# A change to a kernel

A Trainium2 kernel in Tile. Each change is traced through the code before it is run; then its result is given, and at the end why.

## The inputs

From the reference program:

~~~python
kernel_name = 'mk_conv_preact_d4_conv_nchw256_f1c7cb'
~~~

The reference program's inputs, by name, type and shape:

~~~text
x: float32 [4, 256, 56, 56]
L0_conv_reduce_w: float32 [64, 256]
L0_conv_reduce_b: float32 [64]
L0_conv_span_w: float32 [784, 64]
L0_conv_span_b: float32 [784]
L1_conv_w1: float32 [256, 256, 3, 3]
L1_conv_g1: float32 [256]
L1_conv_b1: float32 [256]
L1_conv_rm1: float32 [256]
L1_conv_rv1: float32 [256]
L1_conv_w2: float32 [256, 256, 3, 3]
L1_conv_g2: float32 [256]
L1_conv_b2: float32 [256]
L1_conv_rm2: float32 [256]
L1_conv_rv2: float32 [256]
L2_conv_w1: float32 [64, 256]
L2_conv_bn1_gamma: float32 [64]
L2_conv_bn1_beta: float32 [64]
L2_conv_bn1_mean: float32 [64]
L2_conv_bn1_var: float32 [64]
L2_conv_w2: float32 [784, 64]
L2_conv_b2: float32 [784]
L2_conv_bn2_gamma: float32 [256]
L2_conv_bn2_beta: float32 [256]
L2_conv_bn2_mean: float32 [256]
L2_conv_bn2_var: float32 [256]
L3_conv_W: float32 [256, 256]
L3_conv_b: float32 [256]
~~~

## The kernel

This version passes the check below. Parts that the changes do not touch are left out, as marked.

~~~python
from contextlib import ExitStack
import numpy as np
import concourse.bass as bass
import concourse.tile as tile
from concourse import mybir
from concourse._compat import with_exitstack
from concourse.masks import make_identity
F32 = mybir.dt.float32
AF = mybir.ActivationFunctionType
ALU = mybir.AluOpType
PSUM = bass.MemoryType.PSUM
DRAM = bass.MemoryType.DRAM
P = 128
B, C, H, W = 4, 256, 56, 56
NB = C // P
HW = H * W
PAD = 3
HP, WP = H + 2 * PAD, W + 2 * PAD
R = 64
G, GC = 16, 16
GB = P // GC
KK = 7
CR = 8
NCHUNK = H // CR
GN_EPS = 1e-5
BN_EPS = 1e-5
TY, TX = 3, 8
QY, QX = TY + KK - 1, TX + KK - 1
Q = QY * QX
NTY, NTX = -(-H // TY), W // TX
# ... lines 31 to 41 left out
WT, WPOS = W // 4, 6
CV_ROWS = 20
C1_ROWS = [(0, 20), (20, 38), (38, 56)]
C2_ROWS = [(0, 16), (16, 36), (36, 56)]
ST_ROWS = 4
(L1_G1, L1_B1, L1_M1, L1_V1, L1_G2, L1_B2, L1_M2, L1_V2, L2_G, L2_B, L2_M, L2_V, L3_B) = range(13)
(L0_RB, L2_G1, L2_B1, L2_M1, L2_V1) = range(5)
def run(g):
    for _ in g:
        pass
# ... lines 52 to 71 left out
):
    nc = tc.nc
    const = ctx.enter_context(tc.tile_pool(name="const", bufs=1))
    small = ctx.enter_context(tc.tile_pool(name="small", bufs=3))
# ... lines 76 to 113 left out
    bn = {}
    def batch_norms():
# ... lines 116 to 124 left out
        s1, t1 = bn_fold("bn1", by_channel, L1_G1, L1_B1, L1_M1, L1_V1, NB)
        s2, t2 = bn_fold("bn2", by_channel, L1_G2, L1_B2, L1_M2, L1_V2, NB)
# ... lines 127 to 133 left out
        bn.update(par=par_of, s1=s1, t1=t1, s2=s2, t2=t2, s3=s3, t3=t3, s4=s4_of, t4=t4)
    norm_sb = const.tile([P, 4, B, 2, NB], F32, name="norm_sb")
    norms = [[[norm_sb[:, i, b, k, :] for k in range(2)] for b in range(B)] for i in range(4)]
    def new_sums(n, pool, bufs=2):
        return pool.tile([P, n, 6], F32, name="st", bufs=bufs)
    def norm_steps(st, one_bank, layer, b, cb):
        rstd, shift = (t[:, cb : cb + 1] for t in norms[layer][b])
        mv = small.tile([P, 2], F32, name="mv")
        nc.vector.bn_aggr(mv, st)
        yield
        ps = one_bank()
        nc.tensor.matmul(ps[:, 0:1], gavg_sb, mv[:, 0:1], start=True, stop=True)
        yield
        gm = small.tile([P, 1], F32, name="gm")
        nc.vector.tensor_copy(gm, ps[:, 0:1])
        d = small.tile([P, 1], F32, name="d")
        nc.vector.tensor_sub(d, mv[:, 0:1], gm)
        nc.vector.tensor_mul(d, d, d)
        nc.vector.tensor_add(d, d, mv[:, 1:2])
        yield
        ps = one_bank()
        nc.tensor.matmul(ps[:, 0:1], gavg_sb, d, start=True, stop=True)
        yield
        rsqrt_eps(rstd, ps[:, 0:1], GN_EPS)
        yield
        nc.vector.scalar_tensor_tensor(shift, gm, -1.0, rstd, ALU.mult, ALU.mult)
        yield
    def mark():
        return len(nc.cur_bb.bb.instructions)
    def in_order(since):
        last = {}
        for i in nc.cur_bb.bb.instructions[since:]:
            if i.engine in last:
                tc.add_manual_dep(
                    i,
                    last[i.engine].name,
                    mybir.DependencyInfo(mybir.DependencyClass.NoSync, mybir.DependencyReason.DATA),
                    reason="program order",
                )
            last[i.engine] = i
    def field(t):
        return t[:, ZF : ZF + KK * QX].rearrange("p (y x) -> p y x", x=QX)[:, :, :KK]
    def involution_layer(layer, xin, xout, red, span, sb):
        with ExitStack() as es:
            wpool = es.enter_context(tc.tile_pool(name="iw", bufs=1))
            big = es.enter_context(tc.tile_pool(name="ibig", bufs=1))
            work = es.enter_context(tc.tile_pool(name="iwork", bufs=2))
            banks = es.enter_context(tc.tile_pool(name="banks", bufs=4, space=PSUM))
            def two_banks():
                return banks.tile([P, 2, 512], F32, name="ps")
            def one_bank():
                return two_banks()[:, 0, :]
            xs_of = {}
            def load(b, cb, parts=1):
                t = big.tile([P, HW], F32, name="xs", bufs=3)
                xs_of[b, cb] = t
                n = NCHUNK // parts
                for j in range(0, NCHUNK, n):
                    at = slice(j * CR * W, min(j + n, NCHUNK) * CR * W)
                    nc.sync.dma_start(t[:, at], xin[b][cb][:, at])
# ... lines 194 to 200 left out
            def make_tables(z_sb, zb_sb, span, sb, scratch, eng):
# ... lines 202 to 229 left out
                pair = two_banks()
# ... lines 231 to 246 left out
            def sums(b, cb):
# ... lines 248 to 252 left out
            sums_of = {}
            units = [(b, cb) for b in range(B) for cb in range(NB)]
            columns = [(b, cb, tx) for b, cb in units for tx in range(NTX)]
# ... lines 256 to 258 left out
            def next_strip():
# ... lines 260 to 262 left out
                rstd, shift = (t[:, cb : cb + 1] for t in norms[layer][b])
                st = strip_sb
                strips.append(st)
                lo, hi = max(0, tx * TX - PAD), min(W, tx * TX + TX + PAD)
                at = lo - (tx * TX - PAD)
# ... lines 268 to 280 left out
            def next_windows():
# ... lines 282 to 286 left out
                ps = two_banks().rearrange("p i n -> p (i n)")
# ... lines 288 to 291 left out
                for j in range(1, TY):
                    cut = TY * QX * j
                    at = window(j)
                    nc.sync.dma_start(xw[: Q - cut, at : at + n, :], xw[cut:Q, 0:n, :])
                    eng = nc.sync if layer == 2 or j == 1 else nc.gpsimd
                    eng.dma_start(xw[Q - cut : Q, at : at + n, :], xw[:cut, 1 : 1 + n, :])
            h_of = {}
            def bottleneck(b):
                rstd, shift = norms[layer][b]
# ... lines 301 to 307 left out
                ps = one_bank()
# ... lines 309 to 322 left out
                for j in range(NH):
                    rows = min(ROWS_H, H - j * ROWS_H)
                    ps = one_bank()
# ... lines 326 to 342 left out
            def tap_matrices(b, cb, hooks):
                hp = h_of[b]
                kt = big.tile([Q, GB, TP // PB, NT, PB], F32, name="kt")
                for n in range(GB // 2 * TP // PB):
                    gp, pb = divmod(n, TP // PB)
                    ps = two_banks()
# ... lines 349 to 360 left out
                    if n % 4 == 1:
                        for i in range(2):
                            for k in range(PB):
                                nc.scalar.activation(
# ... lines 365 to 367 left out
                                    bias=zb_sb[:, cb * GB + g0 + i, p0 + k : p0 + k + 1],
# ... lines 369 to 381 left out
            def apply(b, cb, kt, tx, xw):
                img = xs_of[b, cb].rearrange("p (h w) -> p h w", w=W)
                y0 = 0
                for ng, tys, nty, rows in O_PARTS:
                    pair = two_banks()
# ... lines 387 to 403 left out
                    part = un.rearrange("p (i n) -> p i n", i=nb)
# ... lines 405 to 433 left out
            def gx_tile():
                return work.tile([P, CR * W], F32, name="gx", bufs=3)
# ... lines 436 to 439 left out
                    xs_of[None] = big.tile([P, HW], F32, name="xs", bufs=3)
                return xs_of[None][:, at : at + n]
            def channel_mean(b, cb):
                xs = xs_of[b, cb]
                rstd, shift = norms[3][b]
                if cb == 0:
                    first_of[b] = small.tile([P, NB], F32, name="first")
# ... lines 447 to 460 left out
                ps = one_bank()
                pair = two_banks()
                for j in range(4):
                    at = slice(32 * j, 32 * j + 32)
                    nc.tensor.matmul(ps[at, 0:1], by[1], one, start=True, stop=True)
                for j in range(NCHUNK):
                    at = slice(32 * (j % 4), 32 * (j % 4) + 32)
                    nc.tensor.matmul(
                        pair[at, j // 4, : CR * W], by[0], xs[:, j * CR * W : (j + 1) * CR * W], start=True, stop=True
                    )
                add = small.tile([P, 1], F32, name="add")
                nc.vector.tensor_copy(add, ps[:, 0:1])
                for k in range(2):
                    n = min(4, NCHUNK - 4 * k)
                    ms = dead(b, cb, (2 * cb + k) * CR * W, CR * W)
                    nc.scalar.activation(
                        ms[: 32 * n], pair[: 32 * n, k, : CR * W], AF.Identity, bias=add[: 32 * n]
                    )
                    nc.sync.dma_start(m_dram[b][cb][4 * k : 4 * k + n], ms[0 : 32 * n : 32])
                nc.sync.dma_start(m2_of[cb], m_dram[b][cb].rearrange("j (r w) -> (j r) w", w=W))
                yield
            def gate_factors(b):
                w3_sb = [dead(b, 1, 4 * CR * W + ci * C, C) for ci in range(NB)]
                for ci in range(NB):
                    nc.sync.dma_start(w3_sb[ci], w3[ci * P : (ci + 1) * P])
                cf = small.tile([P, NB], F32, name="cf")
                cf_of[b] = cf
                yield
                for co in range(NB):
                    ps = one_bank()
                    for ci in range(NB):
                        nc.tensor.matmul(
                            ps[:, 0:1],
                            w3_sb[ci][:, co * P : (co + 1) * P],
                            first_of[b][:, ci : ci + 1],
                            start=(ci == 0),
                            stop=(ci == NB - 1),
                        )
                    nc.scalar.activation(
                        cf[:, co : co + 1], ps[:, 0:1], AF.Sigmoid, bias=cp[:, co, L3_B : L3_B + 1]
                    )
                yield
                ps = one_bank()
                for i in range(2):
                    at = slice(i * R, i * R + W)
                    for cb in range(NB):
                        nc.tensor.matmul(
                            ps[at, :H],
                            m2_of[cb],
                            cs_sb[:, i * H : (i + 1) * H],
# ... lines 511 to 513 left out
                yield
                for i in range(2):
                    at = slice(i * R, i * R + W)
                    nc.vector.tensor_copy(half[at], ps[at, :H])
                yield
                ps = one_bank()
                nc.tensor.matmul(ps[:H, :W], half, cs2_sb, start=True, stop=True)
                scale = small.tile([P, NB], F32, name="gscale")
                bias = small.tile([P, NB], F32, name="gbias")
                nc.vector.tensor_mul(scale, cf, norms[3][b][0])
                nc.vector.tensor_scalar_add(scale, scale, 1.0)
                nc.vector.tensor_mul(bias, cf, norms[3][b][1])
                gate_of[b] = scale, bias
                yield
                sf = small.tile([H, W], F32, name="sf", bufs=1)
                nc.vector.tensor_copy(sf, ps[:H, :W])
                nc.sync.dma_start(sf_dram[b].rearrange("j (r w) -> (j r) w", w=W), sf)
                yield
            sf_of, gate_of = {}, {}
            def gate_chunk(b, j, cb):
                rstd, shift = norms[3][b]
                at = slice(j * CR * W, (j + 1) * CR * W)
                if cb == 0:
                    sf_of[b] = work.tile([P, CR * W], F32, name="sfb", bufs=2)
                    nc.gpsimd.dma_start(sf_of[b], sf_dram[b][j : j + 1].to_broadcast([P, CR * W]))
                sf = sf_of[b]
                xs = gx_tile()
                nc.gpsimd.dma_start(xs, xout[b][cb][:, at])
                yield
                xn = work.tile([P, CR * W], F32, name="gn", bufs=1)
                nc.gpsimd.tensor_scalar(
                    xn, xs, rstd[:, cb : cb + 1], shift[:, cb : cb + 1], ALU.mult, ALU.add
                )
                scale, bias = (t[:, cb : cb + 1] for t in gate_of[b])
                nc.gpsimd.tensor_scalar(xs, xs, scale, bias, ALU.mult, ALU.add)
                nc.gpsimd.tensor_tensor(xn, xn, sf, ALU.mult)
                nc.gpsimd.tensor_tensor(xs, xs, xn, ALU.add)
                nc.gpsimd.dma_start(ov[b, cb][:, at], xs)
                yield
            def last_gates(b):
                rstd, shift = norms[3][b]
                for j in range(NCHUNK):
                    at = slice(j * CR * W, (j + 1) * CR * W)
                    sf = one_bank()[:, : CR * W]
# ... lines 558 to 566 left out
                    for cb in range(NB):
                        xs = xs_of[b, cb][:, at]
                        xn = gx_tile()
                        nc.scalar.activation(
                            xn, xs, AF.Identity, bias=shift[:, cb : cb + 1], scale=rstd[:, cb : cb + 1]
                        )
                        nc.vector.scalar_tensor_tensor(xn, sf, cf_of[b][:, cb : cb + 1], xn, ALU.add, ALU.mult)
                        eng = nc.vector if cb == 1 else nc.gpsimd
                        eng.tensor_tensor(xs, xs, xn, ALU.add)
                        (nc.sync if cb == 1 else nc.gpsimd).dma_start(ov[b, cb][:, at], xs)
            def step(g):
                return lambda: next(g, None)
            def place(hooks, g, at):
                for n in at:
                    hooks.setdefault(n, []).append(step(g))
            def norm_of(layer, b, cb, st):
                return norm_steps(st, one_bank, layer, b, cb)
            hooks0 = {}
            if layer == 0:
                for cb in range(NB):
                    run(sums(0, cb))
                    run(norm_of(0, 0, cb, sums_of[0, cb]))
                scratch = big.tile([P, HW], F32, name="xs", bufs=3)
                run(bottleneck(0))
                run(make_tables(z_sb, zb_sb, span, sb, scratch, nc.scalar))
                batch_norms()
                n0 = NB * KK * KK * GB + KK * KK + ZN
                z2 = scratch[:, n0 : n0 + G // 2 * ZN].rearrange("p (g z) -> p g z", g=G // 2)
                n0 += G // 2 * ZN
                zb2 = scratch[:Q, n0 : n0 + G * TP].rearrange("p (g t) -> p g t", g=G)
                tables2 = make_tables(z2, zb2, span2, sb2, scratch, nc.sync)
# ... lines 598 to 600 left out
                since = mark()
                place(hooks0, tables2, (3, 14, 21))
                hooks0.setdefault(22, []).append(save)
            else:
                since = mark()
                nc.scalar.dma_start(z_sb, z2_dram)
                nc.scalar.dma_start(zb_sb, zb2_dram)
                run(bottleneck(0))
            next_strip()
            for i in range(NXW):
                hooks0.setdefault(2 + 5 * i, []).extend((next_windows, next_strip))
            def last_column(sums):
                return lambda: sums(NTX - 1)
            def load_step(b, cb):
                return lambda: load(b, cb)
            chunks, begun = [], [0, 0]
            def advance(i):
                def go():
                    if begun[i] < len(chunks):
                        next(chunks[begun[i]], None)
# ... lines 621 to 624 left out
            for u, (b, cb) in enumerate(units):
                hooks = hooks0 if u == 0 else {}
                if prev is not None:
                    pb, pc, st, last_sums = prev
                    hooks.setdefault(1, []).append(last_column(last_sums))
                    place(hooks, norm_of(layer + 1, pb, pc, st), (2, 6, 7, 11, 12, 13))
                    if layer == 2:
                        place(hooks, channel_mean(pb, pc), (13, 17))
                        if pc == 1:
                            place(hooks, gate_factors(pb), (17, 24, 27, 28, 30, 31))
                    if layer == 2 and cb == 1 and b > 0:
                        for n in (16, 22, 28):
                            hooks.setdefault(n, []).extend((next_gate, next_load))
                if b + 1 < B:
                    n = (23 if u == 0 else 16) if layer == 0 else (26, 21)[cb]
                    hooks.setdefault(n, []).append(load_step(b + 1, cb))
                if layer == 0 and cb == 1 and b + 1 < B:
                    place(hooks, norm_of(0, b + 1, 0, sums_of[b + 1, 0]), (15, 19, 20, 24, 25, 26))
                kt = tap_matrices(b, cb, hooks)
                early = [[] for _ in range(NTX)]
                late = [[] for _ in range(NTX)]
                if b + 1 < B:
                    if layer == 0:
                        g = sums(b + 1, cb)
                        if cb == 0:
                            for tx in range(NTX):
                                late[tx].append(step(g))
                        else:
                            late[0] += [step(g)] * 4
                            late[1] += [step(g)] * 4
                            def norm_last():
                                yield from norm_of(0, b + 1, 1, sums_of[b + 1, 1])
                            g = norm_last()
                            late[1].append(step(g))
                            late[2] += [step(g)] * 2
                            late[3] += [step(g)] * 3
                            g = bottleneck(b + 1)
                            late[3].append(step(g))
                            late[4] += [step(g)] * 4
                            late[5] += [step(g)] * 3
                            early[6] += [step(g)] * 2
                    elif cb == 1:
                        g = bottleneck(b + 1)
                        late[0].append(step(g))
                        late[1] += [step(g)] * 2
                        for tx in range(2, 6):
                            late[tx].append(step(g))
                        early[6] += [step(g)] * 2
# ... lines 673 to 675 left out
                        late[1] += [next_load, next_load]
                    for tx in range(2, NTX) if cb == 0 else range(NTX - 1):
                        late[tx] += [next_gate, next_load]
                st = new_sums(NTX, work, 3)
                img = xs_of[b, cb].rearrange("p (h w) -> p h w", w=W)
                def column_sums(tx, st=st, img=img):
                    nc.vector.bn_stats(st[:, tx, :], img[:, :, tx * TX : (tx + 1) * TX])
                for tx in range(NTX):
                    for f in early[tx]:
                        f()
                    apply(b, cb, kt, tx, xws[u * NTX + tx])
                    next_windows()
                    next_strip()
                    if tx > 0:
                        column_sums(tx - 1)
                    for f in late[tx]:
                        f()
                if layer == 0 or b + 1 < B:
                    (nc.gpsimd if layer == 0 else nc.sync).dma_start(xout[b][cb], xs_of[b, cb])
                prev = b, cb, st, column_sums
            b, cb, st, last_sums = prev
            last_sums(NTX - 1)
            run(norm_of(layer + 1, b, cb, st))
            if layer == 2:
                factors = gate_factors(b)
                run(channel_mean(b, cb))
                for _ in range(4):
                    next(factors)
                last_gates(b)
            in_order(since)
    def conv_layer(xin, xout):
# ... lines 707 to 742 stand in the diff
            ph2 = wpool.tile([P, 4, NB, H + 2, WT + 1], F32, name="ph2")
            nc.gpsimd.memset(ph2[:, 0, :, :, 0:1], 0.0)
            nc.gpsimd.memset(ph2[:, 1, :, :, WT : WT + 1], 0.0)
# ... lines 746 to 902 stand in the diff
def _layout(inputs):
    f = {k: np.asarray(v) for k, v in inputs.items()}
    def span(w):
        w = w.reshape(NB, GB, KK * KK, R).transpose(0, 3, 2, 1)
        return w.reshape(NB * R, KK * KK, GB)
    def span_bias(b):
        return np.repeat(b.reshape(G, KK * KK), GC, axis=0)
    def conv(w):
        return w.transpose(1, 2, 3, 0).reshape(C, 9, C)
    cpar = [f[f"L1_conv_{n}"] for n in ("g1", "b1", "rm1", "rv1", "g2", "b2", "rm2", "rv2")]
    cpar += [f[f"L2_conv_bn2_{n}"] for n in ("gamma", "beta", "mean", "var")]
    cpar += [f["L3_conv_b"]]
    rpar = [f["L0_conv_reduce_b"]]
    rpar += [f[f"L2_conv_bn1_{n}"] for n in ("gamma", "beta", "mean", "var")]
    n = np.arange(H)
    angle = 2.0 * np.pi * ((n[:, None] * n[None, :]) % H) / H
    cos, sin = np.cos(angle), np.sin(angle)
    cs2 = np.zeros((P, W))
    cs2[:W] = cos
    cs2[R : R + W] = -sin
    arrays = {
        "x": f["x"],
        "red0": f["L0_conv_reduce_w"].T,
        "red2": f["L2_conv_w1"].T,
        "span0": span(f["L0_conv_span_w"]),
        "span2": span(f["L2_conv_w2"]),
        "sb0": span_bias(f["L0_conv_span_b"]),
        "sb2": span_bias(f["L2_conv_b2"]),
        "wc1": conv(f["L1_conv_w1"]),
        "wc2": conv(f["L1_conv_w2"]),
# ... lines 933 to 939 left out
    return {k: np.ascontiguousarray(v) for k, v in arrays.items()}
def kernel(**inputs):
    import concourse.bacc as _bacc
    from concourse.bass_utils import run_bass_kernel_spmd as _run
    nc = _bacc.Bacc("TRN2", target_bir_lowering=False, num_devices=1)
    arrays, args = {}, []
    for name, a in _layout(inputs).items():
        arrays[f"in_{name}_dram"] = a
        args.append(
            nc.dram_tensor(f"in_{name}_dram", a.shape, mybir.dt.from_np(a.dtype), kind="ExternalInput").ap()
        )
    args.append(nc.dram_tensor("out_0_dram", (B, C, H, W), F32, kind="ExternalOutput").ap())
# ... lines 952 to 955 left out
~~~

## The check

Each version is built for the chip and then run in the instruction-level simulator with its race detector on. The run must end, and the outputs must be finite and agree with the reference within bounds. A version can fail by a data race, a semaphore race, a deadlock, NaN or inf, wrong values, a read of memory that it has not written, or a refusal by the build. The simulator fills memory that was never written with NaN and refuses most reads of bytes that still belong to an earlier tile. Tile gives a tile its slot at its first write; tiles of one tag take their slots in the order in which the code first writes them, while other ready work may be reordered; a deadlock over slots is found when the kernel is built.

## Change 1, to the kernel above

~~~diff
--- before.py
+++ after.py
@@ -707,36 +707,44 @@
         with ExitStack() as es:
             wpool = es.enter_context(tc.tile_pool(name="cw", bufs=1))
             work = es.enter_context(tc.tile_pool(name="cwork", bufs=2))
-            mm_ps = es.enter_context(tc.tile_pool(name="cmm_ps", bufs=6, space=PSUM))
-            gn_ps = es.enter_context(tc.tile_pool(name="cgn_ps", bufs=2, space=PSUM))
+            mm_ps = es.enter_context(tc.tile_pool(name="cmm_ps", bufs=8, space=PSUM))
             def one_bank():
-                return gn_ps.tile([P, 512], F32, name="gn")
-            xb_of = {}
-            def load(b):
-                xb_of[b] = work.tile([P, NB, HW], F32, name="xb", bufs=1)
-                y0 = 0
-                for _, y1 in C1_ROWS:
-                    y1 = min(H, y1 + 1)
-                    for cb in range(NB):
-                        nc.sync.dma_start(xb_of[b][:, cb, y0 * W : y1 * W], xin[b][cb][:, y0 * W : y1 * W])
-                    y0 = y1
-            u_sb = [wpool.tile([P, NB, 3, WPOS, C], F32, name=f"u{i}_sb") for i in range(2)]
-            def weights(i):
-                u, wc = u_sb[i], (wc1, wc2)[i]
+                return mm_ps.tile([P, 512], F32, name="mm")
+            tt, stt = nc.vector.tensor_tensor, nc.vector.scalar_tensor_tensor
+            ptt = nc.gpsimd.tensor_tensor
+            u1_sb = wpool.tile([P, NB, 4, WPOS, C], F32, name="u1_sb")
+            u2_sb = wpool.tile([P, NB, 3, WPOS, C], F32, name="u2_sb")
+            def new_xr():
+                return work.tile([P, CV_ROWS * W], F32, name="xr")
+            def row_weights(u, wc):
+                ws = []
                 for ci in range(NB):
                     w = wc[ci * P : (ci + 1) * P].rearrange("c (y x) n -> c y x n", y=3)
-                    w1 = work.tile([P, 3, C], F32, name="w1")
-                    nc.scalar.dma_start(u[:, ci, :, 0, :], w[:, :, 0, :])
-                    nc.scalar.dma_start(u[:, ci, :, 5, :], w[:, :, 2, :])
+                    w1 = new_xr()[:, : 3 * C].rearrange("p (y n) -> p y n", y=3)
+                    nc.scalar.dma_start(u[:, ci, :3, 0, :], w[:, :, 0, :])
+                    nc.scalar.dma_start(u[:, ci, :3, 5, :], w[:, :, 2, :])
                     nc.scalar.dma_start(w1, w[:, :, 1, :])
-                    w0, w2 = u[:, ci, :, 0, :], u[:, ci, :, 5, :]
-                    u1, u2, u3, u4 = (u[:, ci, :, k, :] for k in range(1, 5))
-                    nc.vector.tensor_tensor(u2, w0, w2, ALU.add)
-                    nc.vector.tensor_tensor(u1, u2, w1, ALU.add)
-                    nc.vector.tensor_tensor(u2, u2, w1, ALU.subtract)
-                    nc.vector.scalar_tensor_tensor(u4, w2, 4.0, w0, ALU.mult, ALU.add)
-                    nc.vector.scalar_tensor_tensor(u3, w1, 2.0, u4, ALU.mult, ALU.add)
-                    nc.vector.scalar_tensor_tensor(u4, w1, -2.0, u4, ALU.mult, ALU.add)
+                    ws.append((w1, *(u[:, ci, :3, k, :] for k in range(WPOS))))
+                yield
+                for w1, w0, u1, u2, u3, u4, w2 in ws:
+                    tt(u2, w0, w2, ALU.add)
+                    tt(u1, u2, w1, ALU.add)
+                    tt(u2, u2, w1, ALU.subtract)
+                    yield
+                for w1, w0, u1, u2, u3, u4, w2 in ws:
+                    stt(u4, w2, 4.0, w0, ALU.mult, ALU.add)
+                    stt(u3, w1, 2.0, u4, ALU.mult, ALU.add)
+                    stt(u4, w1, -2.0, u4, ALU.mult, ALU.add)
+                    yield
+            def y_tile(k):
+                return work.tile([P, NB * CV_ROWS * WT], F32, name=f"y{k}", bufs=1)
+            def column_weights(ci, ks, eng, scratch):
+                at = slice(ks[0], ks[1] + 1, ks[1] - ks[0])
+                w0, w1, w2, w3_ = (u1_sb[:, ci, y, at, :] for y in range(4))
+                s = y_tile(scratch)[:, : 2 * C].rearrange("p (k n) -> p k n", k=2)
+                eng.tensor_tensor(s, w0, w2, ALU.add)
+                eng.tensor_tensor(w3_, s, w1, ALU.subtract)
+                eng.tensor_tensor(w1, s, w1, ALU.add)
             ph1 = wpool.tile([P, 4, CV_ROWS + 2, WT + 1], F32, name="ph1")
             nc.gpsimd.memset(ph1[:, 0, :, 0:1], 0.0)
             nc.gpsimd.memset(ph1[:, 1, :, WT : WT + 1], 0.0)
@@ -746,157 +754,363 @@
             for j in range(4):
                 for y in (0, H + 1):
                     nc.gpsimd.memset(ph2[:, j, :, y, :], 0.0)
-            norm_of = {}
-            def norm(b):
+            scale_of = {}
+            def scales(b):
                 rstd, shift = norms[1][b]
-                shift2 = small.tile([P, NB], F32, name="shift2")
-                nc.vector.tensor_add(shift2, shift, bn["t2"])
-                norm_of[b] = rstd, shift, shift2
+                t = small.tile([P, 3, NB], F32, name="cscale")
+                nc.vector.tensor_add(t[:, 0, :], shift, bn["t2"])
+                nc.vector.reciprocal(t[:, 1, :], rstd)
+                nc.vector.tensor_mul(t[:, 1, :], t[:, 1, :], bn["s2"])
+                nc.vector.tensor_scalar_mul(t[:, 2, :], t[:, 1, :], 1.0 / 6)
+                scale_of[b] = t
+            s1_6 = wpool.tile([P, NB], F32, name="s1_6")
+            nc.vector.tensor_scalar_mul(s1_6, bn["s1"], 1.0 / 6)
+            n_chunks = 3 * B
+            xb_of, v_of, v2_of, xr_of = {}, {}, {}, {}
+            def rows1(i):
+                y0, y1 = C1_ROWS[i % 3]
+                return y0, y1, max(0, y0 - 1), min(H, y1 + 1)
+            def load(i, ci):
+                _, _, lo, hi = rows1(i)
+                xb = work.tile([P, (CV_ROWS + 2) * W], F32, name="xb", bufs=1)
+                xb_of[i, ci] = xb
+                nc.sync.dma_start(xb[:, : (hi - lo) * W], xin[i // 3][ci][:, lo * W : hi * W])
+            def load_residual(i, co):
+                y0, y1 = C2_ROWS[i % 3]
+                xr = new_xr()
+                xr_of[i, co] = xr
+                nc.sync.dma_start(xr[:, : (y1 - y0) * W], xin[i // 3][co][:, y0 * W : y1 * W])
+            def phases(i, ci):
+                y0, y1, lo, hi = rows1(i)
+                n, r0 = y1 - y0 + 2, lo - (y0 - 1)
+                rstd, shift = norms[1][i // 3]
+                if y0 == 0:
+                    nc.vector.memset(ph1[:, :, 0, :], 0.0)
+                if y1 == H:
+                    nc.vector.memset(ph1[:, :, n - 1, :], 0.0)
+                xr = xb_of[i, ci][:, : (hi - lo) * W].rearrange("p (r t j) -> p j r t", t=WT, j=4)
+                for j in range(4):
+                    q, t0 = (j + 1) % 4, (j + 1) // 4
+                    nc.scalar.activation(
+                        ph1[:, q, r0 : r0 + hi - lo, t0 : t0 + WT],
+                        xr[:, j],
+                        AF.Identity,
+                        bias=shift[:, ci : ci + 1],
+                        scale=rstd[:, ci : ci + 1],
+                    )
+                    yield
             def transform(v, ci, ph, n):
                 d = [ph[:, j, :, :WT] for j in range(4)] + [ph[:, j, :, 1:] for j in range(2)]
                 vs = [v[:, k, ci, : n * WT].rearrange("p (r t) -> p r t", t=WT) for k in range(WPOS)]
+                ptt(vs[0], d[0], d[2], ALU.subtract)
+                ptt(vs[5], d[5], d[3], ALU.subtract)
+                yield
                 tmp = [work.tile([P, CV_ROWS + 2, WT], F32, name=f"d{k}", bufs=1) for k in range(3)]
                 a, c, e = (t[:, :n] for t in tmp)
-                tt, stt = nc.vector.tensor_tensor, nc.vector.scalar_tensor_tensor
                 stt(a, d[2], -4.0, d[4], ALU.mult, ALU.add)
+                yield
                 stt(c, d[1], -4.0, d[3], ALU.mult, ALU.add)
+                yield
                 tt(vs[1], a, c, ALU.add)
+                yield
                 tt(vs[2], a, c, ALU.subtract)
+                yield
                 tt(c, d[4], d[2], ALU.subtract)
+                yield
                 tt(e, d[3], d[1], ALU.subtract)
+                yield
                 stt(vs[3], e, 2.0, c, ALU.mult, ALU.add)
+                yield
                 stt(vs[4], e, -2.0, c, ALU.mult, ALU.add)
-                tt(a, d[0], d[2], ALU.subtract)
-                stt(vs[0], c, 0.25, a, ALU.mult, ALU.add)
-                tt(a, d[5], d[3], ALU.subtract)
-                stt(vs[5], e, -4.0, a, ALU.mult, ALU.add)
-            def new_v():
-                return work.tile([P, WPOS, NB, (CV_ROWS + 2) * WT], F32, name="v")
-            def input1(b, i):
-                y0, y1 = C1_ROWS[i]
+                yield
+                stt(vs[0], c, 0.25, vs[0], ALU.mult, ALU.add)
+                yield
+                stt(vs[5], e, -4.0, vs[5], ALU.mult, ALU.add)
+                yield
+            def new_v(key):
+                v_of[key] = work.tile([P, WPOS, NB, (CV_ROWS + 2) * WT], F32, name="v")
+                return v_of[key]
+            def input1(i, ci):
+                y0, y1, _, _ = rows1(i)
                 n = y1 - y0 + 2
-                lo, hi = max(0, y0 - 1), min(H, y1 + 1)
-                rstd, shift, _ = norm_of[b]
-                v = new_v()
+                v = new_v((1, i)) if ci == 0 else v_of[1, i]
+                yield from transform(v, ci, ph1[:, :, :n, :], n)
+            def input2(i, ci):
+                y0, y1 = C2_ROWS[i % 3]
+                v = new_v((2, i)) if ci == 0 else v_of[2, i]
+                yield from transform(v, ci, ph2[:, :, ci, y0 : y1 + 2, :], y1 - y0 + 2)
+            def columns(i, k):
+                y0, y1, _, _ = rows1(i)
+                m = (y1 - y0) // 2
+                v = v_of[1, i][:, k]
+                top, bottom = (
+                    v[:, :, r * WT : (r + 2 * m) * WT].rearrange("p c (r e t) -> p c e r t", e=2, t=WT) for r in (0, 2)
+                )
+                d = [top[:, :, 0], top[:, :, 1], bottom[:, :, 0], bottom[:, :, 1]]
+                for pair in (((1, 2, ALU.add), (2, 1, ALU.subtract)), ((0, 2, ALU.subtract), (1, 3, ALU.subtract))):
+                    t = work.tile([P, 2 * NB, CV_ROWS // 2 * WT], F32, name="v2", bufs=5)
+                    v2_of.setdefault((i, k), []).append(t)
+                    for e, (p, q, op) in enumerate(pair):
+                        o = t[:, e * NB : (e + 1) * NB, : m * WT].rearrange("p c (r t) -> p c r t", t=WT)
+                        ptt(o, d[p], d[q], op)
+            KS = (1, 2, 3, 4, 0, 5)
+            def run_all(items):
+                while items:
+                    items.pop(0)()
+            def conv1(i, after, tail):
+                y0, y1, _, _ = rows1(i)
+                n = y1 - y0
+                m = n // 2 * WT
+                mi = {k: y_tile(t) for k, t in ((1, 0), (2, 1), (3, 2), (4, 3), (0, 4), (5, 5))}
+                mi = {k: t[:, : NB * n * WT] for k, t in mi.items()}
+                a, b = (y_tile(t)[:, : NB * n * WT] for t in (6, 7))
+                for s, k in enumerate(KS):
+                    (va, vb) = v2_of[i, k]
+                    banks = []
+                    for v2, e, y in ((va, 0, 1), (va, 1, 3), (vb, 0, 0), (vb, 1, 2)):
+                        ps = one_bank()
+                        banks.append(ps[:, : NB * m])
+                        for co in range(NB):
+                            for ci in range(NB):
+                                nc.tensor.matmul(
+                                    ps[:, co * m : (co + 1) * m],
+                                    u1_sb[:, ci, y, k, co * P : (co + 1) * P],
+                                    v2[:, e * NB + ci, :m],
+                                    start=(ci == 0),
+                                    stop=(ci == NB - 1),
+                                )
+                    m1, m2, m0, m3 = banks
+                    h = work.tile([P, NB * CV_ROWS // 2 * WT], F32, name="h")[:, : NB * m]
+                    nc.scalar.copy(h, m1)
+                    o = mi[k].rearrange("p (r e t) -> p e r t", e=2, t=WT)
+                    by_row_ = lambda t: t.rearrange("p (r t) -> p r t", t=WT)
+                    tt(o[:, 0], by_row_(h), by_row_(m2), ALU.add)
+                    tt(h, h, m2, ALU.subtract)
+                    run_all(after[2 * s])
+                    stt(o[:, 0], o[:, 0], 0.5, by_row_(m0), ALU.mult, ALU.add)
+                    stt(o[:, 1], by_row_(h), 0.5, by_row_(m3), ALU.mult, ALU.subtract)
+                    if s + 2 < WPOS:
+                        columns(i, KS[s + 2])
+                    if s == 1:
+                        ptt(a, mi[1], mi[2], ALU.add)
+                    if s == 2:
+                        tt(mi[1], mi[2], mi[1], ALU.subtract)
+                    if s == 3:
+                        ptt(b, mi[3], mi[4], ALU.add)
+                    if s == 4:
+                        tt(mi[3], mi[3], mi[4], ALU.subtract)
+                        stt(mi[0], a, -1.0 / 6, mi[0], ALU.mult, ALU.add)
+                        stt(mi[0], b, 1.0 / 24, mi[0], ALU.mult, ALU.add)
+                        ptt(b, b, a, ALU.subtract)
+                    run_all(after[2 * s + 1])
+                def outputs(*js):
+                    for j in js:
+                        y = (mi[0], mi[3], b, mi[5])[j].rearrange("p (c r t) -> p c r t", c=NB, t=WT)
+                        s1 = s1_6 if j in (1, 2) else bn["s1"]
+                        q, t0 = (j + 1) % 4, (j + 1) // 4
+                        for co in range(NB):
+                            nc.scalar.activation(
+                                ph2[:, q, co, y0 + 1 : y1 + 1, t0 : t0 + WT],
+                                y[:, co],
+                                AF.Relu,
+                                bias=bn["t1"][:, co : co + 1],
+                                scale=s1[:, co : co + 1],
+                            )
+                def first():
+                    stt(mi[5], mi[1], 1.0 / 6, mi[5], ALU.mult, ALU.add)
+                    outputs(0)
+                def second():
+                    stt(mi[5], mi[3], 1.0 / 3, mi[5], ALU.mult, ALU.add)
+                    stt(mi[3], mi[3], 0.5, mi[1], ALU.mult, ALU.add)
+                    outputs(2, 3)
+                tail += [first, second, lambda: outputs(1)]
+            def conv2(i, after, sums, tail):
+                y0, y1 = C2_ROWS[i % 3]
+                n = y1 - y0
+                m = n * WT
+                bb = i // 3
+                rstd, sc = norms[1][bb][0], scale_of[bb]
+                v = v_of[2, i]
+                tiles = {}
+                def part(k, co):
+                    if k not in tiles:
+                        tiles[k] = y_tile({"q": 1, "p": 0, "t": 3, "r": 2, "ya": 4, "yd": 5}[k])
+                    return tiles[k][:, co * m : (co + 1) * m]
+                for co in range(NB):
+                    x = xr_of[i, co][:, : n * W]
+                    xj = x.rearrange("p (r t j) -> p j r t", t=WT, j=4)
+                    def residual(y, j, x=xj, co=co):
+                        s = sc[:, 2 if j in (1, 2) else 1, co : co + 1]
+                        y = y.rearrange("p (r t) -> p r t", t=WT)
+                        stt(y, y, s, x[:, j], ALU.mult, ALU.add)
+                    def rectified(y, j, co=co):
+                        nc.scalar.activation(
+                            rj[:, j],
+                            y.rearrange("p (r t) -> p r t", t=WT),
+                            AF.Relu,
+                            bias=sc[:, 0, co : co + 1],
+                            scale=rstd[:, co : co + 1],
+                        )
+                    for s, k in enumerate(KS):
+                        ps = one_bank()[:, :m]
+                        j = 0
+                        for ci in range(NB):
+                            for dy in range(3):
+                                nc.tensor.matmul(
+                                    ps,
+                                    u2_sb[:, ci, dy, k, co * P : (co + 1) * P],
+                                    v[:, k, ci, dy * WT : dy * WT + m],
+                                    start=(j == 0),
+                                    stop=(j == NB * 3 - 1),
+                                )
+                                j += 1
+                        if s == 0:
+                            q = part("q", co)
+                            nc.scalar.copy(q, ps)
+                        elif s == 1:
+                            p = part("p", co)
+                            tt(p, q, ps, ALU.add)
+                            tt(q, ps, q, ALU.subtract)
+                        elif s == 2:
+                            t = part("t", co)
+                            nc.scalar.copy(t, ps)
+                        elif s == 3:
+                            r = part("r", co)
+                            tt(r, t, ps, ALU.add)
+                            tt(t, t, ps, ALU.subtract)
+                        elif s == 4:
+                            res = work.tile([P, CV_ROWS * W], F32, name="res", bufs=1)[:, : n * W]
+                            rj = res.rearrange("p (r t j) -> p j r t", t=WT, j=4)
+                            ya = part("ya", co)
+                            stt(ya, p, -1.0 / 6, ps, ALU.mult, ALU.add)
+                            stt(ya, r, 1.0 / 24, ya, ALU.mult, ALU.add)
+                            residual(ya, 0)
+                            rectified(ya, 0)
+                            tt(r, r, p, ALU.subtract)
+                            residual(r, 2)
+                            rectified(r, 2)
+                        else:
+                            yd = part("yd", co)
+                            stt(yd, q, 1.0 / 6, ps, ALU.mult, ALU.add)
+                            stt(yd, t, 1.0 / 3, yd, ALU.mult, ALU.add)
+                            residual(yd, 3)
+                            rectified(yd, 3)
+                            stt(t, t, 0.5, q, ALU.mult, ALU.add)
+                            residual(t, 1)
+                            rectified(t, 1)
+                        run_all(after[WPOS * co + s])
+                    def finish(x=x, res=res, co=co):
+                        ptt(x, x, res, ALU.add)
+                        nc.gpsimd.dma_start(xout[bb][co][:, y0 * W : y1 * W], x)
+                    def stats(ks, x=x, co=co):
+                        for k in ks:
+                            at = (k * ST_ROWS - y0) * W
+                            nc.vector.bn_stats(sums[co][:, k, :], x[:, at : at + ST_ROWS * W])
+                    ks = list(range(y0 // ST_ROWS, y1 // ST_ROWS))
+                    rest = [finish, lambda f=stats, ks=ks: f(ks[:2]), lambda f=stats, ks=ks: f(ks[2:])]
+                    if co == 0:
+                        for at, f in zip((6, 9, 10), rest):
+                            after[at].append(f)
+                    else:
+                        tail += rest
+            def step(g):
+                return lambda: next(g, None)
+            def place(after, g, at):
+                for k in at:
+                    after[k].append(step(g))
+            order = [(1, 0)]
+            for i in range(1, n_chunks):
+                order += [(1, i), (2, i - 1)]
+            order.append((2, n_chunks - 1))
+            sums_of = {}
+            load(0, 0)
+            weights1, weights2 = row_weights(u1_sb, wc1), row_weights(u2_sb, wc2)
+            next(weights1)
+            run(phases(0, 0))
+            load(0, 1)
+            run(input1(0, 0))
+            next(weights1)
+            column_weights(0, (1, 2), nc.gpsimd, 0)
+            run(phases(0, 1))
+            load(1, 0)
+            run(input1(0, 1))
+            next(weights1)
+            column_weights(1, (1, 2), nc.gpsimd, 1)
+            scales(0)
+            for k in KS[:2]:
+                columns(0, k)
+            run(weights1)
+            for k, (ks, eng) in enumerate((((3, 4), nc.vector), ((0, 5), nc.gpsimd))):
                 for ci in range(NB):
-                    if y0 == 0:
-                        nc.gpsimd.memset(ph1[:, :, 0, :], 0.0)
-                    if y1 == H:
-                        nc.gpsimd.memset(ph1[:, :, n - 1, :], 0.0)
-                    xr = xb_of[b][:, ci, lo * W : hi * W].rearrange("p (r t j) -> p j r t", t=WT, j=4)
-                    r0 = lo - (y0 - 1)
-                    for j in range(4):
-                        q, t0 = (j + 1) % 4, (j + 1) // 4
-                        nc.scalar.activation(
-                            ph1[:, q, r0 : r0 + hi - lo, t0 : t0 + WT],
-                            xr[:, j],
-                            AF.Identity,
-                            bias=shift[:, ci : ci + 1],
-                            scale=rstd[:, ci : ci + 1],
-                        )
-                    transform(v, ci, ph1[:, :, :n, :], n)
-                return v
-            def input2(i):
-                y0, y1 = C2_ROWS[i]
-                v = new_v()
-                for ci in range(NB):
-                    transform(v, ci, ph2[:, :, ci, y0 : y1 + 2, :], y1 - y0 + 2)
-                return v
-            def products(v, u, co, n):
-                ms = {}
-                for k in (1, 2, 3, 4, 0, 5):
-                    ps = mm_ps.tile([P, 512], F32, name="mm")
-                    i = 0
-                    for ci in range(NB):
-                        for dy in range(3):
-                            nc.tensor.matmul(
-                                ps[:, : n * WT],
-                                u[:, ci, dy, k, co * P : (co + 1) * P],
-                                v[:, k, ci, dy * WT : (dy + n) * WT],
-                                start=(i == 0),
-                                stop=(i == NB * 3 - 1),
-                            )
-                            i += 1
-                    ms[k] = ps[:, : n * WT]
-                tmp = [work.tile([P, CV_ROWS * WT], F32, name=f"y{k}") for k in range(6)]
-                p, q, r, t, y0, y3 = (x[:, : n * WT] for x in tmp)
-                tt, stt = nc.vector.tensor_tensor, nc.vector.scalar_tensor_tensor
-                nc.scalar.mul(q, ms[1], -1.0 / 6)
-                stt(p, ms[2], -1.0 / 6, q, ALU.mult, ALU.add)
-                stt(q, ms[2], 1.0 / 6, q, ALU.mult, ALU.add)
-                nc.scalar.mul(t, ms[3], 1.0 / 24)
-                stt(r, ms[4], 1.0 / 24, t, ALU.mult, ALU.add)
-                stt(t, ms[4], -1.0 / 24, t, ALU.mult, ALU.add)
-                tt(y0, ms[0], p, ALU.add)
-                tt(y0, y0, r, ALU.add)
-                stt(y3, t, 8.0, q, ALU.mult, ALU.add)
-                tt(y3, y3, ms[5], ALU.add)
-                stt(q, t, 2.0, q, ALU.mult, ALU.add)
-                stt(p, r, 4.0, p, ALU.mult, ALU.add)
-                return [y.rearrange("p (r t) -> p r t", t=WT) for y in (y0, q, p, y3)]
-            def conv1(v, i):
-                y0, y1 = C1_ROWS[i]
-                for co in range(NB):
-                    ys = products(v, u_sb[0], co, y1 - y0)
-                    for j in range(4):
-                        q, t0 = (j + 1) % 4, (j + 1) // 4
-                        nc.scalar.activation(
-                            ph2[:, q, co, y0 + 1 : y1 + 1, t0 : t0 + WT],
-                            ys[j],
-                            AF.Relu,
-                            bias=bn["t1"][:, co : co + 1],
-                            scale=bn["s1"][:, co : co + 1],
-                        )
-            def conv2(b, v, i, sums):
-                y0, y1 = C2_ROWS[i]
-                n = (y1 - y0) * W
-                rstd, _, shift2 = norm_of[b]
-                for co in range(NB):
-                    xr = work.tile([P, CV_ROWS * W], F32, name="xr", bufs=3)
-                    xs = xr[:, :n]
-                    nc.sync.dma_start(xs, xin[b][co][:, y0 * W : y1 * W])
-                    res = work.tile([P, CV_ROWS * W], F32, name="res", bufs=1)
-                    nc.scalar.activation(
-                        res[:, :n], xs, AF.Identity, bias=shift2[:, co : co + 1], scale=rstd[:, co : co + 1]
-                    )
-                    ys = products(v, u_sb[1], co, y1 - y0)
-                    rj = res[:, :n].rearrange("p (r t j) -> p j r t", t=WT, j=4)
-                    for j in range(4):
-                        nc.vector.scalar_tensor_tensor(
-                            rj[:, j], ys[j], bn["s2"][:, co : co + 1], rj[:, j], ALU.mult, ALU.add
-                        )
-                    nc.vector.scalar_tensor_tensor(xs, res[:, :n], 0.0, xs, ALU.max, ALU.add)
-                    for k in range(y0 // ST_ROWS, y1 // ST_ROWS):
-                        at = (k * ST_ROWS - y0) * W
-                        nc.vector.bn_stats(sums[co][:, k, :], xs[:, at : at + ST_ROWS * W])
-                    nc.gpsimd.dma_start(xout[b][co][:, y0 * W : y1 * W], xs)
-            load(0)
-            norm(0)
-            v = input1(0, 0)
-            weights(0)
-            for b in range(B):
-                for i in range(3):
-                    nv = input1(b, i + 1) if i < 2 else None
-                    if i == 2:
-                        nv = input2(0)
-                    if i == 2 and b + 1 < B:
-                        load(b + 1)
-                    conv1(v, i)
-                    v = nv
-                    if b == 0 and i == 0:
-                        weights(1)
-                sums = [new_sums(H // ST_ROWS, work) for _ in range(NB)]
-                for i in range(3):
-                    if i < 2:
-                        nv = input2(i + 1)
-                        if i == 1 and b + 1 < B:
-                            norm(b + 1)
-                    elif b + 1 < B:
-                        nv = input1(b + 1, 0)
-                    conv2(b, v, i, sums)
-                    v = nv
-                for co in range(NB):
-                    run(norm_steps(sums[co], one_bank, 2, b, co))
+                    column_weights(ci, ks, eng, 2 + 2 * k + ci)
+            run(phases(1, 0))
+            load(1, 1)
+            next(weights2)
+            since = mark()
+            tail1, tail2 = [], []
+            for s, (conv, i) in enumerate(order):
+                after = [[] for _ in range(12)]
+                nxt = order[s + 1] if s + 1 < len(order) else None
+                if conv == 1:
+                    run_all(tail1)
+                    if tail2:
+                        after[0].append(tail2.pop(0))
+                    if nxt is not None and nxt[0] == 2:
+                        j = nxt[1]
+                        place(after, input2(j, 0), (0, 0, 0, 1, 1, 2, 2, 3, 3, 4, 4))
+                        place(after, input2(j, 1), (4, 5, 5, 5, 6, 6, 7, 7, 8, 8, 9))
+                        if j == 0:
+                            place(after, weights2, (5, 7, 9, 11, 11))
+                        if i + 1 < n_chunks:
+                            g = phases(i + 1, 0)
+                            place(after, g, (6, 7, 8, 9, 9))
+                            after[9].append(lambda i=i: load(i + 1, 1))
+                    else:
+                        j = nxt[1]
+                        place(after, input1(j, 0), (0, 0, 0, 1, 1, 2, 2, 3, 3, 4, 4))
+                        g = phases(j, 1)
+                        place(after, g, (5, 5, 5, 5, 5))
+                        after[5].append(lambda j=j: load(j + 1, 0))
+                        place(after, input1(j, 1), (6, 6, 7, 7, 8, 8, 8, 9, 9, 9, 9))
+                        for k in range(2):
+                            after[10].append(lambda j=j, k=k: columns(j, KS[k]))
+                    conv1(i, after, tail1)
+                else:
+                    if i % 3 == 0:
+                        sums_of[i // 3] = [new_sums(H // ST_ROWS, work, 4) for _ in range(NB)]
+                    for k, f in zip((0, 0, 1), tail1):
+                        after[k].append(f)
+                    tail1 = []
+                    for f in tail2:
+                        after[1].append(f)
+                    tail2 = []
+                    load_residual(i, 0)
+                    if nxt is not None and nxt[0] == 1:
+                        j = nxt[1]
+                        place(after, input1(j, 0), (1, 2, 2, 2, 3, 3, 3, 3, 3, 4, 4))
+                        place(after, phases(j, 1), (4, 4, 5, 5, 5))
+                        if j + 1 < n_chunks:
+                            after[5].append(lambda j=j: load(j + 1, 0))
+                        place(after, input1(j, 1), (6, 6, 6, 7, 7, 7, 8, 8, 8, 9, 9))
+                        for k in range(2):
+                            after[9 + k].append(lambda j=j, k=k: columns(j, KS[k]))
+                    elif nxt is not None:
+                        j = nxt[1]
+                        place(after, input2(j, 0), (3, 4, 4, 4, 5, 5, 5, 5, 5, 6, 6))
+                        place(after, input2(j, 1), (6, 7, 7, 7, 8, 8, 8, 9, 9, 10, 10))
+                    after[2].append(lambda i=i: load_residual(i, 1))
+                    if i % 3 == 2 and i + 1 < n_chunks:
+                        after[8].append(lambda i=i: scales(i // 3 + 1))
+                    if i % 3 == 0 and i > 0:
+                        for co in range(NB):
+                            g = norm_steps(sums_of[i // 3 - 1][co], one_bank, 2, i // 3 - 1, co)
+                            place(after, g, [4 + co, 5 + co, 6 + co, 7 + co, 8 + co, 9 + co])
+                    conv2(i, after, sums_of[i // 3], tail2)
+            for f in tail2:
+                f()
+            for co in range(NB):
+                run(norm_steps(sums_of[B - 1][co], one_bank, 2, B - 1, co))
+            in_order(since)
     involution_layer(0, src[0], src[1], red0, span0, sb0)
     conv_layer(src[1], src[2])
     involution_layer(2, src[2], src[3], red2, span2, sb2)
~~~

### Trace

1. Hunks in order.
 - Pools: `cmm_ps` 6 + `cgn_ps` 2 become `cmm_ps` 8, tag `mm`.
 - Weights: `u1_sb` gains a fourth row (`y=3`), `u2_sb` keeps three; `w1` scratch now lives in tag `xr` (bufs 2); `column_weights` uses the `y{k}` tags (bufs 1).
 - Input: `scales`, per-chunk `load` (tag `xb`, bufs 1), `load_residual`, `phases` (ph1), `transform` as a generator, `columns` (tag `v2`, bufs 5).
 - `conv1` becomes a row transform over y0..y7 and `h`; `conv2` uses y0..y5, `res`, `xr`; outputs go through tails.
 - Driver: an `order` list, `after` slots 0..11, `in_order(since)`.

2. Space. Old `wpool`: 73728 + 5280 + 27840 = 106848 B. Old `work`: xb 25088, w1 6144, d 3696, v 29568, y 13440, xr 13440, res 4480, st 672 = 96528. Total 203376.
 New `wpool`: 49152 + 36864 + 5280 + 27840 + 8 = 119144. New `work`: xr 8960, y 17920, xb 4928, d 3696, v 29568, v2 11200, h 2240, res 4480, st 1344 = 84336. Total 203480.
 Growth is 104 B, plus 48 B for `cscale` against `shift2`, and some padding. The Trainium skill (SBUF) gives about 208 KiB usable, 212992 B, leaving about 9.5 KB for const and small. Their full list is left out; the old version fitted beside nearly the same sum. PSUM is 8 banks before and after.

3. Is the fourth weight row written before it is read? `at = slice(ks[0], ks[1] + 1, ks[1] - ks[0])` picks {1,2}, {3,4}, {0,5}; all three pairs run for both `ci`, so `w3_` exists for every k. Pair (1,2) runs after that ci's add/subtract step. The later `stt` step reads k=0, k=5 and the `w1` tile, none of them altered yet. Pairs (3,4) and (0,5) come after `run(weights1)`.

4. Row arithmetic. Weights become w0, s+w1, w2, s−w1. `columns` gives d1+d2, d2−d1, d0−d2, d1−d3. Output 0 is 0.5(m1+m2)+m0, and output 1 is 0.5(m1−m2)−m3, the two-output identity. With n = 20, m is 140 per co; the pair layout `(r e t)` over both co works because n is 20 or 18. Banks use 280 of 512 columns. The second co's start clears bits only after the first group has stopped, so its data stay.

5. Column arithmetic. Old y2 = 4(m3+m4)/24 − (m1+m2)/6 = (b−a)/6, matching `b` scaled by `s1_6`. y1 = (mi3/2 + mi1)/6, also scaled. y3 adds mi1/6 and mi3/3. `transform` reaches 0.25c + d0 − d2 and −4e + d5 − d3 as before. In conv2, rstd·(y·s2/rstd + x) + shift + t2 equals the old residual; 1/6 sits in `sc[:, 2]` for j = 1, 2.

6. Do the generators complete? `transform` has 11 yields: one first pair, eight for a, c, v1, v2, c, e, v3, v4, two final. Every `place` tuple for `input1` or `input2` holds 11 entries. `phases` needs four calls and gets five. `weights2` needs five after its DMA step: (5,7,9,11,11). `norm_steps` needs six and gets six.

7. ph1 and xb order. First trip: `phases(1,0)` precedes the loop; conv1(0) runs input1(1,0) in slots 0–4, phases(1,1) and load(2,0) in 5, input1(1,1) in 6–9, columns in 10. conv1(1): phases(2,0) in 6–9, then load(2,1). conv2(0): input1(2,0) ends in 4 ahead of phases(2,1), because it was appended first; load(3,0) follows in 5. Last: conv1(11) loads nothing, and conv2(9) has j+1 = 12 and skips.
 Rows: chunk 0 zeroes row 0 and fills 1..21; chunk 1 fills 0..19; chunk 2 fills 0..18 and zeroes 19. All n rows are written.

8. Could `input2` read ph2 too early? conv1(0)'s tail writes rows 1..20 before conv1(1), and input2(0) needs 0..17. conv1(1)'s tail runs in conv2(0), giving up to 38; input2(1) needs 16..37. conv1(2)'s tail runs in conv2(1); input2(2), rows 36..57, runs in conv1(3), whose own rows 1..20 are overwritten only in conv2(2). At the end conv1(11)'s tail uses slots 0, 0, 1 of conv2(10), ahead of input2(11) at 3.

9. Single-slot y tags under `in_order` are the deadlock suspicion. conv2 first writes y1 at s=0 (old mi2, finished), y0 at s=1 (old mi1, last read by `second` in slot 0), y3 at s=2 (mi4, finished), y2 at s=3 (mi3, last read by `outputs(1)` in slot 1), y4 at s=4 and y5 at s=5 (read in slot 0). Every reader precedes the reuse. conv1 after conv1 drains `tail1` first.

10. Other slots. `res`: co 0 is read by `finish` in slot 6, and co 1 rewrites it at slot 10's matmuls; co 1's finish runs in slot 0 or 1 of the next conv. `xr`: (i,1) is loaded in slot 2, after the left-over stats of (i−1,1) in slot 1; (i,0) follows stats in slot 10 of the previous conv2. Weight scratch ends at slot 11 of conv1(1), before load_residual(0,0).
 `v2`: four live plus two new after one pair's matmuls fits five slots. `v`: v(2,0) replaces v(1,0), last read by columns at s=3 of conv1(0). `st`: two tiles per image over four slots; norms for image b−1 start in slot 4 after the last stats in slot 1, and k covers 0–3, 4–8, 9–13.

11. Engine legality. `ptt` touches only v, ph, v2, a, b, x and res, all SBUF; m1..m3 and `ps` go to ScalarE or VectorE, one PSUM input each. The Trainium skill (PSUM) bars GpSimd there, and no line breaks that. Norm banks share tag `mm`, each read one slot after its matmul, with eight banks turning over.

12. Closures: `finish` and `stats` bind x, res and co; `tail +=` mutates the list passed in; driver lambdas bind i, j, k. No stale name appears.

13. Forecast: no fault found on the printed lines. The riskiest access is conv2's write of y2 while conv1's last output still needs mi[3]; `zip((0, 0, 1), tail1)` puts that read before s=3. The leftover risk is the unseen const total beside 203480 B.

Verdict before the run: it passes the check (chance of passing: 88 in 100).

### Result

The version passed the check.

## Why change 1 passed

A near version deadlocked:

~~~text
DeadlockException: Deadlock detected!
Tile xb_8535 (needed by I-8536, InstDMACopy from kernel.py::777) is waiting for a slot of tag 'xb' (without tag= or offset=, a tile's tag is its name) of pool 'cwork' (bufs=1); all of that tag's slots are held by xb_8203.
Tile y0_8321 (needed by I-8351, InstTensorTensor from kernel.py::887) is waiting for a slot of tag 'y0' (without tag= or offset=, a tile's tag is its name) of pool 'cwork' (bufs=1); all of that tag's slots are held by y0_8077.
[cut]
~~~

From that version to this one:

~~~diff
--- before.py
+++ after.py
@@ -855,6 +855,6 @@
                         ptt(o, d[p], d[q], op)
             KS = (1, 2, 3, 4, 0, 5)
-            def run_all(items, n):
-                for _ in range(min(n, len(items))):
+            def run_all(items):
+                while items:
                     items.pop(0)()
             def conv1(i, after, tail):
@@ -887,5 +887,5 @@
                     tt(o[:, 0], by_row_(h), by_row_(m2), ALU.add)
                     tt(h, h, m2, ALU.subtract)
-                    run_all(after[2 * s], 99)
+                    run_all(after[2 * s])
                     stt(o[:, 0], o[:, 0], 0.5, by_row_(m0), ALU.mult, ALU.add)
                     stt(o[:, 1], by_row_(h), 0.5, by_row_(m3), ALU.mult, ALU.subtract)
@@ -903,5 +903,5 @@
                         stt(mi[0], b, 1.0 / 24, mi[0], ALU.mult, ALU.add)
                         ptt(b, b, a, ALU.subtract)
-                    run_all(after[2 * s + 1], 99)
+                    run_all(after[2 * s + 1])
                 def outputs(*js):
                     for j in js:
@@ -999,5 +999,5 @@
                             residual(t, 1)
                             rectified(t, 1)
-                        run_all(after[WPOS * co + s], 99)
+                        run_all(after[WPOS * co + s])
                     def finish(x=x, res=res, co=co):
                         ptt(x, x, res, ALU.add)
@@ -1053,4 +1053,5 @@
                 nxt = order[s + 1] if s + 1 < len(order) else None
                 if conv == 1:
+                    run_all(tail1)
                     if tail2:
                         after[0].append(tail2.pop(0))
~~~

The place most easily broken is the one spot where two conv1 calls run back to back, `order = [(1, 0)]` followed by (1, 1). conv1 leaves three closures in `tail1` that still read its single-slot y tiles. `first` and `second` read `mi[1]`, which lives in tag `y0`. The next conv1 writes a new `y0` at s=0, through `tt(o[:, 0], by_row_(h), by_row_(m2), ALU.add)`.

`run_all(tail1)`, at the head of the conv1 branch, issues those reads first. It also fills ph2 rows 1 to 20 before `input2(0, 0)` starts.

The near version lacks that line. conv1(0)'s closures waited for conv2(0), after all of conv1(1). Under `in_order`, conv1(1)'s first y write waits for a slot whose last reader is queued later. The message says this: y0_8321, wanted by InstTensorTensor I-8351, waits on y0_8077. The xb pair is likely a consequence, with xb_8203's reader behind the stalled work.

The `run_all` signature edits are inert, since no list reaches 99 entries. The rule comes from the message and the task's slot rule: under a forced program order such as `in_order`, a bufs=1 tag needs every old reader on the writing engine issued before the next first write. The build found the cycle, so there was no program. `zip((0, 0, 1), tail1)` also dropped three of six closures.

On a chip. No chip run of this version is shown, and a pass in the simulator leaves that open.

The trace in hindsight. The forecast was right. Step 9 decided it: "conv1 after conv1 drains `tail1` first", with step 8 placing that tail before conv1(1). Step 13 ranked conv2's `y2` write as riskiest; the near run points to `y0` between the first two conv1 calls.
Step 6 is false in "`weights2` needs five after its DMA step": `row_weights` has five yields in all, so four remain, and five are placed.
Step 10 is false in "four live plus two new after one pair's matmuls fits five slots": after those matmuls two are live, plus two new makes four.
Step 11 is false in "`ptt` touches only v, ph, v2, a, b, x and res": `ptt(a, mi[1], mi[2], ALU.add)` and `ptt(b, mi[3], mi[4], ALU.add)` also read the `mi` tiles, which are SBUF, so its conclusion stands.
Step 2's totals recount to 203376 and 203480 B. The pass settles its doubt over the left-out const total. It also leaves no deadlock in the single-slot tags.

To carry over. When work is deferred into closures that read bufs=1 tiles under a forced program order, find every place where the same stage runs twice in a row and check that the closures are issued before the second run's first write of each tag.
